# A change to a kernel

A Trainium2 kernel in raw Bass. Each change is traced through the code before it is run; then its result is given, and at the end why.

## The inputs

The reference program's inputs, by name, type and shape:

~~~text
L0_attn_hidden_states: float32 [1, 1024, 256]
L0_attn_ln1_w: float32 [256]
L0_attn_W_in: float32 [256, 770]
L0_attn_conv_w: float32 [4, 512]
L0_attn_conv_b: float32 [512]
L0_attn_dt_bias: float32 [2]
L0_attn_A_log: float32 [2]
L0_attn_D: float32 [2]
L0_attn_norm_w: float32 [256]
L0_attn_W_out: float32 [256, 256]
L0_attn_ln2_w: float32 [256]
L0_attn_w1: float32 [256, 1024]
L0_attn_w3: float32 [256, 1024]
L0_attn_w2: float32 [1024, 256]
L0_ffn_factors: float32 [8, 256, 256]
L0_ffn_bias: float32 [256]
L1_attn_W_Q: float32 [32, 256, 64]
L1_attn_W_K: float32 [8, 256, 64]
L1_attn_W_V: float32 [8, 256, 64]
L1_attn_W_O: float32 [8, 64, 256]
L1_ffn_gate_w: float32 [8, 256]
L1_ffn_w1: float32 [8, 704, 256]
L1_ffn_w3: float32 [8, 704, 256]
L1_ffn_w2: float32 [8, 256, 704]
~~~

## The kernel

This version passes the check below. Parts that the changes do not touch are left out, as marked.

~~~python
from contextlib import ExitStack
import numpy as np
import concourse.bass as bass
from concourse import mybir
F32 = mybir.dt.float32
BF16 = mybir.dt.bfloat16
I32 = mybir.dt.int32
U32 = mybir.dt.uint32
ALU = mybir.AluOpType
ACT = mybir.ActivationFunctionType
AX_X = mybir.AxisListType.X
P = 128
T = 1024
TT = T // P
D = 256
KD = D // P
GT = 4
GROUPS = TT // GT
GW = GT * P
EPS = 1e-5
# ... lines 21 to 27 left out
HEADS = 8
# ... lines 29 to 32 left out
E = 8
I = 704
IH = I // 2
IB = (I + P - 1) // P
# ... lines 37 to 51 stand in the diff
        def sem(name):
            return ctx.enter_context(nc.semaphore(name))
        def view(tensor, start, *dims):
            n = int(np.prod(dims))
            a = tensor[:, start:start + n]
            if len(dims) == 2:
                return a.rearrange("p (a b) -> p a b", a=dims[0])
            if len(dims) == 3:
                return a.rearrange("p (a b c) -> p a b c", a=dims[0], b=dims[1])
            return a
        early = sb("early", 2 * E * KD * I)
        mid = sb("mid", E * IB * D)
        at = 0
# ... lines 65 to 80 left out
        at = 0
# ... lines 82 to 91 left out
        state = view(mid, at, 2, H_SSD, P); at += 2 * H_SSD * P
        assert at <= E * IB * D
        qT = view(mid, 0, QB, T)
        kT = view(mid, QB * T, QB, T)
        v_sb = view(mid, 2 * QB * T, TT, QKV)
# ... lines 97 to 112 stand in the diff
        eaT = view(work, at, 2, IB, P); at += 2 * IB * P
        ey = view(work, at, 2, D); at += 2 * D
        assert at <= 7 * 1024
        cst = sb("cst", N_CONST)
        ident, le_m, gt_m, lt_m, ones = (cst[:, c:c + P] for c in (C_IDENT, C_LE, C_GT, C_LT, C_ONES))
        iota = cst[:, C_IOTA:C_IOTA + 24]
        small = sb("small", N_SMALL)
        bias_sb = sb("bias_sb", D)
        gate_t = sb("gate_sb", KD * E); gate_sb = view(gate_t, 0, KD, E)
        ident_b = sb("ident_b", P, BF16)
        neg_s = sb("neg_s", H_SSD * P, BF16)
        neg_a = sb("neg_a", P, BF16)
        stats_t = sb("stats", TT * 6); stats = view(stats_t, 0, TT, 6)
        mv_t = sb("mv", TT * 2); mv = view(mv_t, 0, TT, 2)
# ... lines 127 to 133 stand in the diff
        dec_t = sb("dec", 2 * TT * H_SSD)
        dec = view(dec_t, 0, 2, TT, H_SSD)
        nmax = sb("nmax", TT * HEADS)
# ... lines 137 to 150 stand in the diff
        s_small, s_const, s_win, s_mixw, s_ffnw = (sem(n) for n in (
            "small_loaded", "const_loaded", "win_loaded", "wout_loaded", "ffnw_loaded"))
# ... lines 153 to 159 stand in the diff
            "variance", "rstd", "normalised", "transposed", "feature_major"))
        s_var2, s_rstd2 = sem("variance2"), sem("rstd2")
        s_proj, s_evac, s_conv, s_xbc = (sem(n) for n in ("in_proj", "in_evac", "conv_tap", "conv_silu"))
        s_dtp, s_dtv, s_dta = sem("dt_proj"), sem("dt_vector"), sem("dt_scalar")
        s_decp, s_dec, s_dd = sem("decay_sum"), sem("decay_exp"), sem("decay_dt")
        s_ramp, s_front_tr, s_front_seg, s_front_g = (sem(n) for n in (
            "ramp", "chunk_transposed", "segments", "bc_product"))
        s_tok, s_exp, s_mt, s_ce, s_ddx = (sem(n) for n in ("chunk_tokens", "decays", "mt", "ce", "ddx"))
        s_y, s_st, s_state, s_yg, s_sq, s_ss = (sem(n) for n in (
            "y_sum", "state_sum", "state", "y_gated", "y_squared", "square_sum"))
        s_yv, s_yr = sem("y_variance"), sem("y_rstd")
        s_wn = sem("wout_scaled")
        s_mo, s_r2 = sem("mixer_out"), sem("mixer_residual")
        s_xr = sem("x_plus_residual")
        s_gu, s_sg, s_fa, s_fo, s_x1 = (sem(n) for n in (
            "ffn_gate_up", "ffn_silu", "ffn_act", "ffn_out", "x1"))
        s_fsum, s_wqsum = sem("factors_summed"), sem("wq_summed")
        s_xb, s_mx, s_x2 = sem("x_plus_bias"), sem("mixing"), sem("x2")
        s_qkv, s_qa, s_qd = sem("qkv"), sem("qkv_scalar"), sem("qkv_vector")
        s_sc, s_max, s_pr, s_pt, s_pT, s_pv = (sem(n) for n in (
# ... lines 180 to 194 stand in the diff
            g, j = divmod(q, 12)
            if j < 4:
                return qT[:, j, g * GW:(g + 1) * GW], float(DH) ** -0.5
            if j < 8:
# ... lines 199 to 201 left out
        PH_MIX, PH_FFN, PH_FAC, PH_ATT, PH_MOE = range(5)
        IN_FILLS = [(g, fb) for g in range(GROUPS) for fb in range(2, 6)] + [(g, fb) for g in range(GROUPS)
                                                                            for fb in range(2)]
        LAST = TILES_MAX - 1
        @block.sync
        def _(sp):
            xv = x_in.rearrange("(t p) d -> p t d", p=P)
            for g in range(GROUPS):
                sp.dma_start(x[:, g * GT:(g + 1) * GT, :], xv[:, g * GT:(g + 1) * GT, :]).then_inc(s_x[g], 16)
            sp.dma_start(win_sb, w_in.rearrange("(k p) n -> p k n", p=P)).then_inc(s_win, 16)
            sp.dma_start(wout_sb, w_out.rearrange("(k p) n -> p k n", p=P)).then_inc(s_mixw, 16)
            sp.dma_start(fac_sb, factors).then_inc(s_fac, 16)
            sp.dma_start(wq_sb, wq).then_inc(s_wq, 16)
            sp.dma_start(fw13, f_w13).then_inc(s_ffnw, 16)
# ... lines 216 to 224 stand in the diff
            sp.wait_ge(s_x1, TT)
            sp.dma_start(wo_sb, wo.rearrange("(c p) n -> p c n", p=P)).then_inc(s_wo, 16)
            sp.wait_ge(s_qa, GROUPS * 6)
            sp.wait_ge(s_qd, GROUPS * 6)
# ... lines 229 to 250 stand in the diff
            sp.wait_ge(s_out, TT * 16)
        @block.gpsimd
        def _(pool):
            n_pool = [0]
            def link(ins):
                n_pool[0] += 1
# ... lines 257 to 265 stand in the diff
                return a.unsqueeze(2).broadcast_to([P, H_SSD, P])
            def rstds(ph, g):
                pool.wait_ge(s_var, GROUPS * ph + g + 1)
                c = slice(g * GT, (g + 1) * GT)
                nc.gpsimd.tensor_tensor(rstd[:, c], veps[:, c], mhalf[:, c], ALU.pow).then_inc(s_rstd, 1)
                if ph == PH_MIX:
                    pool.wait_ge(s_var2, g + 1)
                    nc.gpsimd.tensor_tensor(rstd2[:, c], veps2[:, c], mhalf[:, c],
# ... lines 274 to 279 stand in the diff
            nc.gpsimd.tensor_scalar(fac_sb[:, 0], fac_sb[:, 0], float(1.0 / np.sqrt(RANK)), None,
                                    ALU.mult).then_inc(s_fsum, 1)
            for c in range(TT):
                b = c % 2
# ... lines 284 to 287 left out
                nc.gpsimd.tensor_tensor(by_head(ramp[:, b]), le_m.unsqueeze(1).broadcast_to([P, H_SSD, P]),
                                        along(dts[1][:, c, :]), ALU.mult).then_inc(s_ramp, 1)
# ... lines 290 to 295 left out
                if c < TT - 1:
                    nc.gpsimd.tensor_tensor(by_head(ddx[:, b]), tok[:, b, 0:P].unsqueeze(1).broadcast_to([P, H_SSD, P]),
                                            along(dts[2][:, c, :]), ALU.mult).then_inc(s_ddx, 1)
                if c > 0:
                    pool.wait_ge(s_exp, c + 1)
                    nc.gpsimd.tensor_tensor(by_head(ce[:, b]), cv[:, 2:4, c * P:(c + 1) * P],
                                            by_head(decays[:, b, 2 * P:]), ALU.mult).then_inc(s_ce, 1)
            pool.wait_ge(s_yv, 1)
            nc.gpsimd.tensor_tensor(rstd2[:, :], veps2[:, :], mhalf[:, :], ALU.pow).then_inc(s_yr, 1)
            for g in range(GROUPS):
                rstds(PH_FFN, g)
            for t in range(TT):
                pool.wait_ge(s_r2, t + 1)
                nc.gpsimd.tensor_tensor(x[:, t, :], x[:, t, :], xn[:, t, :], ALU.add).then_inc(s_xr, 1)
            pool.wait_ge(s_wq, 16)
            for r in range(1, QH):
                ins = nc.gpsimd.tensor_tensor(wq_sb[:, 0], wq_sb[:, 0], wq_sb[:, r], ALU.add)
                if r < QH - 1:
                    link(ins)
            ins.then_inc(s_wqsum, 1)
            pool.wait_ge(s_gate, 32)
            for g in range(GROUPS):
                rstds(PH_FAC, g)
# ... lines 319 to 343 stand in the diff
            def link(ins):
                n_act[0] += 1
                ins.then_inc(s_act, 1)
                act.wait_ge(s_act, n_act[0])
            def feature_major(ph, g, scale_col=None):
                act.wait_ge(s_tr, GROUPS * ph + g + 1)
                for k in range(KD):
                    dst = hT[:, k, g * GW:(g + 1) * GW]
                    if scale_col is None:
                        last = nc.scalar.copy(dst, ps[:, k, :])
                    else:
                        last = nc.scalar.activation(dst, ps[:, k, :], ACT.Copy,
                                                    scale=small[:, scale_col + k:scale_col + k + 1])
                last.then_inc(s_hT, 1)
            act.dma_start(cst[:, 0:P], const_in[:, 0:P]).then_inc(s_ident, 16)
            act.dma_start(small[:, :], small_in).then_inc(s_small, 16)
            act.dma_start(cst[:, P:], const_in[:, P:]).then_inc(s_const, 16)
# ... lines 361 to 364 left out
            def projected(q):
# ... lines 366 to 370 left out
                else:
                    c = fb - 2
                    nc.scalar.copy(xpad[:, c, TAPS - 1 + g * GW:TAPS - 1 + (g + 1) * GW], bank)
                    last = nc.scalar.activation(
                        cv[:, c, g * GW:(g + 1) * GW], bank, ACT.Identity,
                        scale=small[:, C_CONVW + 4 * c + 3:C_CONVW + 4 * c + 4],
                        bias=small[:, C_CONVB + c:C_CONVB + c + 1])
# ... lines 378 to 426 left out
            for q in range(0, GROUPS * 12, 2):
# ... lines 428 to 430 left out
                dst, scale = qkv_dst(q)
                nc.scalar.activation(dst, ps[:, 2 + q % 6, :], ACT.Copy, scale=scale).then_inc(s_qa, 1)
            def attend(u):
# ... lines 434 to 439 left out
                nc.scalar.activation(probs[u % 4][:, 0:w], src, ACT.Exp, bias=nmax[:, u:u + 1],
                                     accum_out=psums[:, u:u + 1]).then_inc(s_pr, 1)
            def probs_feature_major(u):
# ... lines 443 to 446 left out
                nc.scalar.copy(pT[u % 4][:, 0:w],
                               ps[:, 4:6, :].rearrange("p a b -> p (a b)")[:, 0:w]).then_inc(s_pT, 1)
            def z_feature_major(i):
                act.wait_ge(s_pv, (i + 1) * HEADS // 2)
# ... lines 451 to 467 stand in the diff
                nc.scalar.activation(eg, ps[:, 0:2, 0:IH], ACT.Silu).then_inc(s_esg, 1)
            def expert_aT(i, b):
                act.wait_ge(s_eat, i + 1)
                nc.scalar.copy(eaT[:, b, 0:4, :].rearrange("p a b -> p (a b)"), ps[:, 4, :]).then_inc(s_eaa, 1)
            def expert_y(i, b, first=False):
                act.wait_ge(s_ey, i + 1)
# ... lines 474 to 481 stand in the diff
                expert_aT(i, i)
                expert_silu(i + 1)
                expert_y(i, i, first=True)
            with act.Fori(1, LAST // 2) as j:
# ... lines 486 to 492 left out
        def _(dve):
            n_dve = [0]
            def link(ins):
                n_dve[0] += 1
                ins.then_inc(s_dve, 1)
                dve.wait_ge(s_dve, n_dve[0])
            V = nc.vector
            def variances(ph, src, g):
                for t in range(g * GT, (g + 1) * GT):
                    if ph == PH_FFN:
                        dve.wait_ge(s_r2, t + 1)
                    elif ph == PH_FAC:
# ... lines 505 to 512 stand in the diff
                    ins = V.bn_aggr(mv[:, t, :], stats[:, t, :])
                link(ins)
                c = slice(g * GT, (g + 1) * GT)
                if ph == PH_FFN:
                    link(V.tensor_tensor(veps2[:, c], mv[:, c, 0], mv[:, c, 0], ALU.mult))
                    V.scalar_tensor_tensor(veps[:, c], mv[:, c, 1], EPS, veps2[:, c], ALU.add,
                                           ALU.add).then_inc(s_var, 1)
                else:
                    V.tensor_scalar(veps[:, c], mv[:, c, 1], EPS, None, ALU.add).then_inc(s_var, 1)
            def normalise(ph, src, g):
                dve.wait_ge(s_rstd, GROUPS * ph + g + 1)
                for t in range(g * GT, (g + 1) * GT):
                    if ph > 0:
                        dve.wait_ge(s_tr, GROUPS * (ph - 1) + g + 1)
                    if ph == PH_FFN:
                        V.tensor_scalar(hh[:, t, :], src[:, t, :], rstd[:, t:t + 1], None,
                                        ALU.mult).then_inc(s_hh, 1)
                    else:
                        V.tensor_scalar(hh[:, t, :], src[:, t, :], mv[:, t, 0:1], rstd[:, t:t + 1],
                                        ALU.subtract, ALU.mult).then_inc(s_hh, 1)
# ... lines 533 to 535 left out
            for g in range(GROUPS):
                c = slice(g * GT, (g + 1) * GT)
                dve.wait_ge(s_rstd, g + 1)
                link(V.tensor_tensor(veps2[:, c], rstd[:, c], rstd[:, c], ALU.mult))
                link(V.tensor_tensor(veps2[:, c], veps2[:, c], mv[:, c, 1], ALU.mult))
                V.tensor_scalar(veps2[:, c], veps2[:, c], EPS, None, ALU.add).then_inc(s_var2, 1)
            for g in range(GROUPS):
# ... lines 543 to 545 left out
                for t in range(g * GT, (g + 1) * GT):
                    V.tensor_scalar(hh[:, t, :], x[:, t, :], mv[:, t, 0:1], rstd2[:, t:t + 1],
                                    ALU.subtract, ALU.mult).then_inc(s_hh, 1)
# ... lines 549 to 611 left out
            for c in range(TT):
# ... lines 613 to 625 left out
                for h in range(H_SSD):
                    ins = V.scalar_tensor_tensor(
# ... lines 628 to 671 left out
            for q in range(1, GROUPS * 12, 2):
                dve.wait_ge(s_qkv, q + 1)
                dst, scale = qkv_dst(q)
                V.tensor_scalar(dst, ps[:, 2 + q % 6, :], scale, None, ALU.mult).then_inc(s_qd, 1)
            def row_max(u):
# ... lines 677 to 679 left out
                V.tensor_reduce(nmax[:, u:u + 1], src, AX_X, ALU.max, negate=True).then_inc(s_max, 1)
            def normalised(u):
                w = (u // HEADS + 1) * P
                dve.wait_ge(s_pr, u + 1)
                V.reciprocal(pinv[:, u:u + 1], psums[:, u:u + 1]).then_inc(s_pinv, 1)
                dve.wait_ge(s_pinv, u + 1)
                V.tensor_scalar(probs[u % 4][:, 0:w], probs[u % 4][:, 0:w], pinv[:, u:u + 1], None,
                                ALU.mult).then_inc(s_pn, 1)
# ... lines 688 to 757 stand in the diff
                V.tensor_tensor(ea[:, b].rearrange("p (a c) -> p a c", a=2), eg, ps[:, 2:4, 0:IH],
                                ALU.mult).then_inc(s_ea, 1)
# ... lines 760 to 765 stand in the diff
                V.tensor_copy(eaT[0:ILAST, b, 5, :], ps[0:ILAST, 5, P:2 * P]).then_inc(s_ead, 1)
            expert_xT(0, 0)
            expert_xT(1, 1)
# ... lines 769 to 774 left out
            expert_xT(LAST, 0)
            expert_aT(LAST - 2, 0)
            expert_act(LAST - 1, 1)
            expert_aT(LAST - 1, 1)
# ... lines 779 to 788 stand in the diff
            mm = nc.tensor.matmul
            def transposes(ph, g):
                if ph or g:
                    pe.wait_ge(s_hT, GROUPS * ph + g)
                for t in range(g * GT, (g + 1) * GT):
                    pe.wait_ge(s_hh, TT * ph + t + 1)
                    for k in range(KD):
                        last = nc.tensor.transpose(ps[:, k, (t % GT) * P:(t % GT + 1) * P],
                                                   hh[:, t, k * P:(k + 1) * P], ident)
                last.then_inc(s_tr, 1)
# ... lines 799 to 801 left out
            pe.wait_ge(s_const, 16)
            pe.wait_ge(s_win, 16)
            for q, (g, fb) in enumerate(IN_FILLS):
                if q < 2 * CONV_BLOCKS and q % CONV_BLOCKS == 0:
                    pe.wait_ge(s_hT, g + 1)
# ... lines 807 to 821 left out
            mm(ps[:, 6, 16:32], ones, da, start=True, stop=True).then_inc(s_decp, 1)
# ... lines 823 to 844 left out
            def back(c):
# ... lines 846 to 941 left out
            pe.wait_ge(s_qa, GROUPS * 6)
            pe.wait_ge(s_qd, GROUPS * 6)
# ... lines 944 to 955 left out
            def probs_transposed(u):
# ... lines 957 to 960 left out
                for j in range(i + 1):
                    last = nc.tensor.transpose(ps[:, 4 + j // 4, (j % 4) * P:(j % 4 + 1) * P],
                                               probs[u % 4][:, j * P:(j + 1) * P], ident)
                last.then_inc(s_pt, 1)
            def attended(m):
# ... lines 966 to 972 stand in the diff
                        last = mm(ps[h * DH:(h + 1) * DH, 6 + i % 2, pair * P:(pair + 1) * P],
                                  v_sb[:, j, n * DH:(n + 1) * DH], pT[(2 * m + h) % 4][:, j * P:(j + 1) * P],
                                  start=(j == 0), stop=(j == i))
                last.then_inc(s_pv, 1)
            def attention_out(i):
                pe.wait_ge(s_zT, i + 1)
                for c in range(QB):
# ... lines 980 to 1008 stand in the diff
                    last = nc.tensor.transpose(ps[:, 7, k * P:(k + 1) * P], xs[:, b, k * P:(k + 1) * P], ident)
                last.then_inc(s_ext, 1)
            def expert_up(i, b):
                e = nc.tensor.value_load(eid[0:1, bass.ds(i, 1)], min_val=0, max_val=E - 1)
# ... lines 1013 to 1028 left out
            def expert_down(i, b, first=False):
# ... lines 1030 to 1032 left out
                if not first:
                    pe.wait_ge(s_eyc, i)
                we = ew2[:, bass.ds(e, 1), :].rearrange("p e (c n) -> p (e c) n", c=IB)
                for c in range(IB):
                    w = min(P, I - c * P)
# ... lines 1038 to 1044 stand in the diff
            expert_up(0, 0)
            pe.wait_ge(s_e2, (E + 1) * 16)
            def body(i, b, first=False):
                pe.wait_ge(s_exT, i + 2)
# ... lines 1049 to 1063 left out
def constants():
# ... lines 1065 to 1067 left out
    c[:, C_LE:C_LE + P] = r[:, None] <= r[None, :]
    c[:, C_GT:C_GT + P] = r[:, None] > r[None, :]
    c[:, C_LT:C_LT + P] = r[:, None] < r[None, :]
    c[:, C_ONES:C_ONES + P] = 1.0
# ... lines 1072 to 1077 stand in the diff
    from concourse.bass_utils import run_bass_kernel_spmd as run
    a = {k: np.asarray(v) for k, v in inputs.items()}
    def cols(v, n):
        return v.reshape(n, P).T
    def chunks(w):
        return w.reshape(w.shape[0] // P, P, w.shape[1]).transpose(1, 0, 2)
    small = np.concatenate(
# ... lines 1085 to 1088 left out
        axis=1)
# ... lines 1090 to 1121 left out
        args.append(nc.dram_tensor(name, v.shape, mybir.dt.from_np(v.dtype), kind="ExternalInput").ap())
# ... lines 1123 to 1126 left out
~~~

## The check

Each version is built for the chip and then run in the instruction-level simulator with its race detector on. The run must end, and the outputs must be finite and agree with the reference within bounds. A version can fail by a data race, a semaphore race, a deadlock, NaN or inf, wrong values, a read of memory that it has not written, or a refusal by the build. The simulator fills memory that was never written with NaN and refuses most reads of bytes that still belong to an earlier tile.

## Change 1, to the kernel above

~~~diff
--- before.py
+++ after.py
@@ -37,15 +37,18 @@
 ILAST = I - (IB - 1) * P
 TOP = 2
 TILES_MAX = TOP * T // P + E - 1
+SLOT_TILES = E * TT + 1
+SLOT_W = D + 2
 MASK = -1.0e30
 C_LN1, C_NORM, C_LN2, C_CONVW, C_CONVB, C_DTB, C_ALOG, C_D = 0, 2, 4, 6, 22, 26, 28, 30
 N_SMALL = 32
 C_IDENT, C_LE, C_GT, C_LT, C_ONES, C_NEGS, C_NEGA, C_IOTA = 0, 128, 256, 384, 512, 640, 768, 896
-N_CONST = C_IOTA + 24
+C_TOKEN = C_IOTA + 24
+N_CONST = C_TOKEN + TT + 1
 def build(nc, x_in, small_in, const_in, w_in, w_out, f_w13, f_w2, factors, ffn_bias, wq, wk, wv, wo,
           gate, m_w1, m_w3, m_w2, m_w2t, out):
-    slots_in = nc.dram_tensor("expert_in", [TILES_MAX * P, D], F32, kind="Internal").ap()
-    slots_out = nc.dram_tensor("expert_out", [TILES_MAX * P, D], F32, kind="Internal").ap()
+    slots_in = nc.dram_tensor("expert_in", [SLOT_TILES * P, SLOT_W], F32, kind="Internal").ap()
+    slots_out = nc.dram_tensor("expert_out", [TOP * T + P, D], F32, kind="Internal").ap()
     with ExitStack() as ctx:
         def sb(name, cols, dt=F32):
             return ctx.enter_context(nc.sbuf_tensor(name, [P, cols], dt))
@@ -97,16 +100,18 @@
         ew2 = view(mid, 0, E, IB * D)
         x_t = sb("x", TT * D); x = view(x_t, 0, TT, D)
         xn_t = sb("xn", TT * D); xn = view(xn_t, 0, TT, D)
-        hh_t = sb("hh", TT * D); hh = view(hh_t, 0, TT, D)
+        hh_t = sb("hh", TT * SLOT_W)
+        slot_rows = view(hh_t, 0, TT, SLOT_W); hh = slot_rows[:, :, 0:D]
         hT_t = sb("hT", KD * T); hT = view(hT_t, 0, KD, T)
         work = sb("work", 7 * 1024)
+        routed_T = view(hT_t, 1024, 2, KD * P)
         probs = [work[:, b * 1024:(b + 1) * 1024] for b in range(3)] + [hT_t[:, 0:1024]]
         pT = [work[:, 3072:4096], work[:, 4096:5120], xn_t[:, 0:1024], xn_t[:, 1024:2048]]
         zT = view(work, 5120, QB, P)
         wo_sb = view(work, 6144, QB, D)
         sgate = [view(work, 0, GW), view(work, GW, GW)]
         at = 0
-        xs = view(work, at, 2, D); at += 2 * D
+        xs = view(work, at, 2, SLOT_W); at += 2 * SLOT_W
         xsT = view(work, at, 2, KD, P); at += 2 * D
         eg = view(work, at, 2, IH); at += I
         ea = view(work, at, 2, I); at += 2 * I
@@ -127,7 +132,7 @@
         veps = sb("veps", TT); rstd = sb("rstd", TT)
         veps2 = sb("veps2", TT); rstd2 = sb("rstd2", TT)
         mhalf = sb("mhalf", TT)
-        zero = sb("zero", D)
+        pad = sb("pad", SLOT_W)
         dts_t = sb("dts", 10 * TT * H_SSD)
         dts = [view(dts_t, i * TT * H_SSD, TT, H_SSD) for i in range(10)]
         ea_log = sb("ea_log", H_SSD)
@@ -137,14 +142,23 @@
         psums = sb("psums", TT * HEADS)
         pinv = sb("pinv", TT * HEADS)
         rt_t = sb("rt", 8 * TT * E)
-        rt = [view(rt_t, i * TT * E, TT, E) for i in range(8)]
+        prob_e, top_v, chosen = (view(rt_t, i * TT * E, TT, E) for i in range(3))
+        onehot = view(rt_t, 3 * TT * E, TT, TOP, E)
+        slot_e = view(rt_t, 5 * TT * E, TT, TOP, E)
+        rank_e = view(rt_t, 7 * TT * E, TT, E)
+        base_e = view(dts_t, 0, TT + 1, E)
         rs_t = sb("rs", 12 * TT)
         rs = [rs_t[:, i * TT:(i + 1) * TT] for i in range(12)]
+        top_f = view(rs_t, 8 * TT, TT, TOP)
+        slot_f = view(rs_t, 10 * TT, TT, TOP)
         top_i_t = sb("top_i", TT * 8, U32); top_i = view(top_i_t, 0, TT, 8)
-        slot_i_t = sb("slot_i", TOP * TT, U32); slot_i = view(slot_i_t, 0, TOP, TT)
+        slot_i_t = sb("slot_i", TOP * TT, U32); slot_i = view(slot_i_t, 0, TT, TOP)
         ecmp = view(bias_sb, 0, 24, E)
-        eid_f = sb("eid_f", 24)
+        eid_f = bias_sb[:, 216:240]
         eid = sb("eid", 24, I32)
+        region = sb("region", 24, I32)
+        dest = top_i_t[:, 0:24]
+        dest_now = slot_i_t[:, 0:2]
         ps = ctx.enter_context(nc.psum_tensor("ps", [P, 8, 512], F32))
         s_x = [sem(f"x_loaded{g}") for g in range(GROUPS)]
         s_ident = sem("identity_loaded")
@@ -153,7 +167,7 @@
         s_fac, s_wq, s_kv, s_wo, s_gate = (sem(n) for n in (
             "factors_loaded", "wq_loaded", "kv_loaded", "wo_loaded", "gate_loaded"))
         s_e13, s_e2 = sem("expert_w13_loaded"), sem("expert_w2_loaded")
-        s_zeroed, s_zerodma = sem("zero_set"), sem("slots_cleared")
+        s_pad, s_padded = sem("pad_set"), sem("slots_padded")
         s_cbf = sem("bf16_constants")
         s_pool0 = sem("pool_constants")
         s_var, s_rstd, s_hh, s_tr, s_hT = (sem(n) for n in (
@@ -180,15 +194,17 @@
             "scores", "row_max", "exponentials", "probs_transposed", "pT", "attended"))
         s_pinv, s_pn = sem("sum_reciprocal"), sem("probs_normalised")
         s_zT, s_ao, s_x3 = sem("zT"), sem("attn_out"), sem("x3")
-        s_lg, s_rv, s_ra, s_cnt = sem("logits"), sem("router_vector"), sem("router_scalar"), sem("counts")
-        s_slots, s_scat = sem("slots"), sem("scattered")
+        s_rT, s_rTc, s_lg, s_lmax, s_lexp, s_chosen, s_cnt = (sem(n) for n in (
+            "routed_transposed", "routed_T", "logits", "logit_max", "logit_exp", "chosen", "counts"))
+        s_slots, s_scat, s_table, s_dest = sem("slots"), sem("scattered"), sem("tile_table"), sem("destinations")
+        s_dnow = sem("destinations_copied")
         s_xs = [sem(f"slot_tile_loaded{b}") for b in range(2)]
         s_ext, s_exT, s_eg, s_eu, s_esg, s_ea = (sem(n) for n in (
             "slot_tile_transposed", "slot_tile_T", "expert_gate", "expert_up", "expert_silu", "expert_act"))
         s_eat, s_eaa, s_ead, s_ey, s_eyc = (sem(n) for n in (
             "act_transposed", "act_T_scalar", "act_T_vector", "expert_y", "expert_y_copied"))
         s_eys = [sem(f"expert_y_stored{b}") for b in range(2)]
-        s_gath = sem("gathered")
+        s_back = [sem(f"expert_y_loaded{g}") for g in range(GROUPS)]
         s_fin, s_out = sem("final"), sem("stored")
         s_dve, s_act, s_pool = sem("vector_chain"), sem("scalar_chain"), sem("pool_chain")
         def qkv_dst(q):
@@ -216,9 +232,11 @@
             sp.dma_start(fw2, f_w2.rearrange("(f p) n -> p f n", p=P)).then_inc(s_ffnw, 16)
             sp.dma_start(bias_sb[:, :], ffn_bias).then_inc(s_gate, 16)
             sp.dma_start(gate_sb, gate).then_inc(s_gate, 16)
-            sp.wait_ge(s_zeroed, 1)
-            for i in range(TILES_MAX):
-                sp.dma_start(slots_in[i * P:(i + 1) * P, :], zero[:, :]).then_inc(s_zerodma, 16)
+            sp.wait_ge(s_pad, 1)
+            for e in range(E):
+                sp.dma_start(slots_in[e * T:(e + 1) * T, :].rearrange("(t p) w -> p t w", p=P),
+                             pad[:, :].unsqueeze(1).broadcast_to([P, TT, SLOT_W])).then_inc(s_padded, 16)
+            sp.dma_start(slots_in[E * T:, :], pad[:, :]).then_inc(s_padded, 16)
             sp.wait_ge(s_r2, TT)
             sp.dma_start(wk_sb, wk).then_inc(s_kv, 16)
             sp.dma_start(wv_sb, wv).then_inc(s_kv, 16)
@@ -229,22 +247,28 @@
             for e in range(E):
                 sp.dma_start(ew1[:, e], m_w1[:, e]).then_inc(s_e13, 16)
                 sp.dma_start(ew3[:, e], m_w3[:, e]).then_inc(s_e13, 16)
-            sp.wait_ge(s_x3, TT)
-            for e in range(E):
-                sp.dma_start(ew2[:, e, 0:(IB - 1) * D], m_w2[:, e]).then_inc(s_e2, 16)
-            sp.dma_start(mid[0:ILAST, :].rearrange("p (e r) -> p e r", e=E)[:, :, (IB - 1) * D:],
-                         m_w2t).then_inc(s_e2, 16)
             def load_slots(i, b):
-                sp.dma_start(xs[:, b], slots_in[bass.ts(i, P), :]).then_inc(s_xs[b], 16)
+                tile = nc.sync.value_load(region[0:1, bass.ds(i, 1)], min_val=0, max_val=SLOT_TILES - 1)
+                sp.dma_start(xs[:, b], slots_in[bass.ts(tile, P), :]).then_inc(s_xs[b], 16)
+            sp.wait_ge(s_table, 1)
             sp.wait_ge(s_scat, TOP * TT * 16)
             for b in range(2):
                 load_slots(b, b)
             with sp.Fori(0, LAST // 2 - 1) as j:
                 for b in range(2):
                     sp.wait_ge(s_ext, 2 * j + b + 1)
+                    sp.wait_ge(s_dest, 2 * j + b + 1)
                     load_slots(2 * j + b + 2, b)
             sp.wait_ge(s_ext, LAST - 1)
+            sp.wait_ge(s_dest, LAST - 1)
             load_slots(LAST, 0)
+            for b in range(2):
+                sp.wait_ge(s_eys[b], 16 * ((TILES_MAX + 1 - b) // 2))
+            back = slots_out[0:TOP * T, :].rearrange("(t p k) d -> p t k d", p=P, k=TOP)
+            for g in range(GROUPS):
+                c = slice(g * GT, (g + 1) * GT)
+                for k, dst in enumerate((xn, hh)):
+                    sp.dma_start(dst[:, c, :], back[:, c, k, :]).then_inc(s_back[g], 16)
             for t in range(TT):
                 sp.wait_ge(s_fin, t + 1)
                 sp.dma_start(out[t * P:(t + 1) * P, :], x[:, t, :]).then_inc(s_out, 16)
@@ -257,9 +281,10 @@
                 ins.then_inc(s_pool, 1)
                 pool.wait_ge(s_pool, n_pool[0])
             nc.gpsimd.memset(mhalf[:, :], -0.5).then_inc(s_pool0, 1)
-            nc.gpsimd.memset(zero[:, :], 0.0).then_inc(s_zeroed, 1)
             nc.gpsimd.memset(xpad[:, :, 0:TAPS - 1], 0.0).then_inc(s_pool0, 1)
             pool.wait_ge(s_pool0, 2)
+            nc.gpsimd.memset(pad[:, 0:D], 0.0)
+            nc.gpsimd.memset(pad[:, D + 1:], -1.0)
             def by_head(a):
                 return a.rearrange("p (h l) -> p h l", h=H_SSD)
             def along(a):
@@ -274,6 +299,8 @@
                                             ALU.pow).then_inc(s_rstd2, 1)
             for g in range(GROUPS):
                 rstds(PH_MIX, g)
+            pool.wait_ge(s_const, 16)
+            nc.gpsimd.tensor_copy(pad[:, D:D + 1], cst[:, C_TOKEN + TT:C_TOKEN + TT + 1]).then_inc(s_pad, 1)
             pool.wait_ge(s_fac, 16)
             for r in range(1, RANK):
                 link(nc.gpsimd.tensor_tensor(fac_sb[:, 0], fac_sb[:, 0], fac_sb[:, r], ALU.add))
@@ -319,25 +346,35 @@
                 for t in range(g * GT, (g + 1) * GT):
                     pool.wait_ge(s_hh, TT * PH_FAC + t + 1)
                     nc.gpsimd.tensor_tensor(x[:, t, :], x[:, t, :], bias_sb[:, :], ALU.add).then_inc(s_xb, 1)
-            for ph in (PH_ATT, PH_MOE):
-                for g in range(GROUPS):
-                    rstds(ph, g)
-            pool.wait_ge(s_zerodma, TILES_MAX * 16)
-            pool.wait_ge(s_slots, 1)
-            pool.wait_ge(s_hh, TT * PH_MOE + TT)
+            for g in range(GROUPS):
+                rstds(PH_ATT, g)
+            pool.wait_ge(s_padded, (E + 1) * 16)
             for t in range(TT):
+                pool.wait_ge(s_var, GROUPS * PH_MOE + t + 1)
+                nc.gpsimd.tensor_tensor(rstd[:, t:t + 1], veps[:, t:t + 1], mhalf[:, t:t + 1],
+                                        ALU.pow).then_inc(s_rstd, 1)
+                pool.wait_ge(s_slots, t + 1)
                 for k in range(TOP):
                     nc.gpsimd.indirect_dma_start(
-                        out=slots_in, out_offset=bass.IndirectOffsetOnAxis(ap=slot_i[:, k, t:t + 1], axis=0),
-                        in_=hh[:, t, :], in_offset=None).then_inc(s_scat, 16)
-            pool.wait_ge(s_scat, TOP * TT * 16)
-            for b in range(2):
-                pool.wait_ge(s_eys[b], 16 * ((TILES_MAX + 1 - b) // 2))
-            for t in range(TT):
-                for k, dst in enumerate((xn, hh)):
-                    nc.gpsimd.indirect_dma_start(
-                        out=dst[:, t, :], out_offset=None, in_=slots_out,
-                        in_offset=bass.IndirectOffsetOnAxis(ap=slot_i[:, k, t:t + 1], axis=0)).then_inc(s_gath, 16)
+                        out=slots_in, out_offset=bass.IndirectOffsetOnAxis(ap=slot_i[:, t, k:k + 1], axis=0),
+                        in_=slot_rows[:, t, :], in_offset=None).then_inc(s_scat, 16)
+            def return_rows(i, b, first=False):
+                pool.wait_ge(s_dest, i + 1)
+                if not first:
+                    pool.wait_ge(s_eys[b], 8 * (i - b))
+                nc.gpsimd.tensor_copy(dest_now[:, b:b + 1], dest[:, bass.ds(i, 1)]).then_inc(s_dnow, 1)
+                pool.wait_ge(s_dnow, i + 1)
+                pool.wait_ge(s_eyc, i + 1)
+                nc.gpsimd.memset(pad[:, 0:1], 0.0)
+                nc.gpsimd.indirect_dma_start(
+                    out=slots_out, out_offset=bass.IndirectOffsetOnAxis(ap=dest_now[:, b:b + 1], axis=0),
+                    in_=ey[:, b], in_offset=None).then_inc(s_eys[b], 16)
+            for i in range(2):
+                return_rows(i, i, first=True)
+            with pool.Fori(1, LAST // 2) as j:
+                for b in range(2):
+                    return_rows(2 * j + b, b)
+            return_rows(LAST, 0)
         @block.scalar
         def _(act):
             n_act = [0]
@@ -451,17 +488,32 @@
                 if i >= 1:
                     act.wait_ge(s_ao, i)
                 nc.scalar.copy(zT.rearrange("p a b -> p (a b)"), ps[:, 6 + i % 2, :]).then_inc(s_zT, 1)
-            for u in range(TT * HEADS + 5):
+            def routed_feature_major(i):
+                act.wait_ge(s_rT, i + 1)
+                if i >= 2:
+                    act.wait_ge(s_lg, i - 1)
+                nc.scalar.copy(routed_T[:, i % 2], ps[:, 6 + i % 2, 0:D]).then_inc(s_rTc, 1)
+            def logits_exp(i):
+                act.wait_ge(s_lmax, i + 1)
+                nc.scalar.activation(prob_e[:, i, :], ps[:, 6 + i % 2, D:D + E], ACT.Exp, bias=rs[0][:, i:i + 1],
+                                     accum_out=rs[1][:, i:i + 1]).then_inc(s_lexp, 1)
+            for u in range((TT + 1) * HEADS + 5):
+                if u >= 2 * HEADS and u % HEADS == 0:
+                    routed_feature_major(u // HEADS - 2)
+                if u >= 2 * HEADS and u % HEADS == 2:
+                    logits_exp(u // HEADS - 2)
                 if 3 <= u < TT * HEADS + 3:
                     probs_feature_major(u - 3)
                 if u < TT * HEADS:
                     attend(u)
-                if u >= HEADS and u % HEADS == 4:
+                if HEADS <= u < (TT + 1) * HEADS and u % HEADS == 4:
                     z_feature_major(u // HEADS - 1)
-            for g in range(GROUPS):
-                feature_major(PH_MOE, g)
-            act.wait_ge(s_rv, 1)
-            nc.scalar.activation(rt[1], rt[0], ACT.Exp).then_inc(s_ra, 1)
+                if u == (TT + 1) * HEADS - 1:
+                    act.wait_ge(s_x3, TT)
+                    for e in range(E):
+                        act.dma_start(ew2[:, e, 0:(IB - 1) * D], m_w2[:, e]).then_inc(s_e2, 16)
+                    act.dma_start(mid[0:ILAST, :].rearrange("p (e r) -> p e r", e=E)[:, :, (IB - 1) * D:],
+                                  m_w2t).then_inc(s_e2, 16)
             def expert_silu(i):
                 act.wait_ge(s_eg, i + 1)
                 act.wait_ge(s_ea, i)
@@ -474,8 +526,6 @@
                 if not first:
                     act.wait_ge(s_eys[b], 8 * (i - b))
                 nc.scalar.copy(ey[:, b], ps[:, 6, 0:D]).then_inc(s_eyc, 1)
-                act.wait_ge(s_eyc, i + 1)
-                act.dma_start(slots_out[bass.ts(i, P), :], ey[:, b]).then_inc(s_eys[b], 16)
             act.wait_ge(s_eg, 1)
             nc.scalar.activation(eg, ps[:, 0:2, 0:IH], ACT.Silu).then_inc(s_esg, 1)
             for i in range(2):
@@ -505,8 +555,6 @@
                         dve.wait_ge(s_x1, t + 1)
                     elif ph == PH_ATT:
                         dve.wait_ge(s_x2, t + 1)
-                    elif ph == PH_MOE:
-                        dve.wait_ge(s_x3, t + 1)
                     ins = V.bn_stats(stats[:, t, :], src[:, t, :])
                 link(ins)
                 for t in range(g * GT, (g + 1) * GT):
@@ -688,70 +736,80 @@
             def add_attention(i):
                 dve.wait_ge(s_ao, i + 1)
                 V.tensor_tensor(x[:, i, :], x[:, i, :], ps[:, 6 + i % 2, 0:D], ALU.add).then_inc(s_x3, 1)
-            for u in range(TT * HEADS + 7):
+            iota_e = iota[:, 0:E].unsqueeze(1).broadcast_to([P, TOP, E])
+            def route_variance(t):
+                dve.wait_ge(s_x3, t + 1)
+                link(V.bn_stats(stats[:, t, :], x[:, t, :]))
+                link(V.bn_aggr(mv[:, t, :], stats[:, t, :]))
+                V.tensor_scalar(veps[:, t:t + 1], mv[:, t, 1:2], EPS, None, ALU.add).then_inc(s_var, 1)
+            def route_normalise(t):
+                dve.wait_ge(s_rstd, GROUPS * PH_MOE + t + 1)
+                V.tensor_scalar(hh[:, t, :], x[:, t, :], mv[:, t, 0:1], rstd[:, t:t + 1],
+                                ALU.subtract, ALU.mult).then_inc(s_hh, 1)
+            def route_max(t):
+                dve.wait_ge(s_lg, t + 1)
+                V.tensor_reduce(rs[0][:, t:t + 1], ps[:, 6 + t % 2, D:D + E], AX_X, ALU.max,
+                                negate=True).then_inc(s_lmax, 1)
+            def route_choice(t):
+                dve.wait_ge(s_lexp, t + 1)
+                link(V.reciprocal(rs[2][:, t:t + 1], rs[1][:, t:t + 1]))
+                link(V.tensor_scalar(prob_e[:, t, :], prob_e[:, t, :], rs[2][:, t:t + 1], None, ALU.mult))
+                link(V.max(top_v[:, t, :], prob_e[:, t, :]))
+                link(V.max_index(top_i[:, t, :], top_v[:, t, :], prob_e[:, t, :]))
+                link(V.tensor_copy(top_f[:, t, :], top_i[:, t, 0:TOP]))
+                link(V.tensor_tensor(onehot[:, t], iota_e, top_f[:, t, :].unsqueeze(2).broadcast_to([P, TOP, E]),
+                                     ALU.is_equal))
+                V.tensor_tensor(chosen[:, t, :], onehot[:, t, 0, :], onehot[:, t, 1, :],
+                                ALU.add).then_inc(s_chosen, 1)
+                V.tensor_copy(slot_rows[:, t, D:D + 1], cst[:, C_TOKEN + t:C_TOKEN + t + 1])
+                V.tensor_copy(slot_rows[:, t, D + 1:], top_f[:, t, 0:1])
+            def route_slots(t):
+                dve.wait_ge(s_cnt, t + 1)
+                before = ps[:, 6 + t % 2, D + E:D + 2 * E]
+                totals = ps[:, 6 + t % 2, D + 2 * E:D + 3 * E]
+                V.tensor_tensor(rank_e[:, t, :], base_e[:, t, :], before, ALU.add)
+                link(V.tensor_tensor(base_e[:, t + 1, :], base_e[:, t, :], totals, ALU.add))
+                link(V.tensor_tensor(slot_e[:, t], onehot[:, t],
+                                     rank_e[:, t, :].unsqueeze(1).broadcast_to([P, TOP, E]), ALU.mult))
+                link(V.tensor_reduce(slot_f[:, t, :], slot_e[:, t], AX_X, ALU.add))
+                V.tensor_copy(slot_i[:, t, :], slot_f[:, t, :]).then_inc(s_slots, 1)
+            link(V.tensor_scalar(base_e[:, 0, :], iota[:, 0:E], float(T), None, ALU.mult))
+            for u in range((TT + 1) * HEADS + 5):
                 if u < TT * HEADS:
                     row_max(u)
                 if 1 <= u < TT * HEADS + 1:
                     normalised(u - 1)
-                if u >= HEADS and u % HEADS == 6:
+                if HEADS <= u < (TT + 1) * HEADS and u % HEADS == 5:
                     add_attention(u // HEADS - 1)
-            for g in range(GROUPS):
-                variances(PH_MOE, x, g)
-            for g in range(GROUPS):
-                normalise(PH_MOE, x, g)
-            dve.wait_ge(s_lg, 1)
-            logits = ps[:, 2, 0:TT * E].rearrange("p (t e) -> p t e", e=E)
-            def over_e(a):
-                return a.unsqueeze(2).broadcast_to([P, TT, E])
-            link(V.tensor_reduce(rs[0], logits, AX_X, ALU.max))
-            V.tensor_tensor(rt[0], logits, over_e(rs[0]), ALU.subtract).then_inc(s_rv, 1)
-            dve.wait_ge(s_ra, 1)
-            link(V.tensor_reduce(rs[1], rt[1], AX_X, ALU.add))
-            link(V.reciprocal(rs[2], rs[1]))
-            link(V.tensor_tensor(rt[1], rt[1], over_e(rs[2]), ALU.mult))
-            for t in range(TT):
-                ins = V.max(rt[2][:, t, :], rt[1][:, t, :])
-            link(ins)
-            for t in range(TT):
-                ins = V.max_index(top_i[:, t, :], rt[2][:, t, :], rt[1][:, t, :])
-            link(ins)
-            iota_e = iota[:, 0:E].unsqueeze(1).broadcast_to([P, TT, E])
+                    route_variance(u // HEADS - 1)
+                if HEADS <= u < (TT + 1) * HEADS and u % HEADS == 6:
+                    route_normalise(u // HEADS - 1)
+                if u >= 2 * HEADS and u % HEADS == 1:
+                    route_max(u // HEADS - 2)
+                if u >= 2 * HEADS and u % HEADS == 2:
+                    route_choice(u // HEADS - 2)
+                if u >= 2 * HEADS and u % HEADS == 4:
+                    route_slots(u // HEADS - 2)
+            link(V.tensor_scalar(rs[8], iota[:, 0:E], float(P), None, ALU.mult))
+            link(V.scalar_tensor_tensor(rs[9], iota[:, 0:E], -float(T), base_e[:, TT, :], ALU.mult, ALU.add))
+            link(V.tensor_tensor(prob_e, rs[9].unsqueeze(2).broadcast_to([P, E, TT]),
+                                 rs[8].unsqueeze(1).broadcast_to([P, E, TT]), ALU.is_gt))
+            link(V.tensor_reduce(rs[9], prob_e, AX_X, ALU.add))
+            link(V.tensor_tensor_scan(rs[8], cst[:, C_ONES:C_ONES + E], rs[9], 0.0, ALU.mult, ALU.add))
+            link(V.tensor_tensor(ecmp, iota.unsqueeze(2).broadcast_to([P, 24, E]),
+                                 rs[8].unsqueeze(1).broadcast_to([P, 24, E]), ALU.is_ge))
+            link(V.tensor_reduce(eid_f, ecmp, AX_X, ALU.add))
+            link(V.tensor_tensor(ecmp, ecmp, rs[9].unsqueeze(1).broadcast_to([P, 24, E]), ALU.mult))
+            first_tile = bias_sb[:, 192:216]
+            link(V.tensor_reduce(first_tile, ecmp, AX_X, ALU.add))
+            link(V.scalar_tensor_tensor(first_tile, eid_f, float(TT), first_tile, ALU.mult, ALU.subtract))
+            link(V.tensor_tensor(first_tile, first_tile, iota, ALU.add))
+            V.tensor_scalar(region[:, :], first_tile, float(SLOT_TILES - 1), None, ALU.min)
+            V.tensor_scalar(eid[:, :], eid_f, float(E - 1), None, ALU.min).then_inc(s_table, 1)
+            link(V.tensor_tensor(rs[3], top_v[:, :, 0], top_v[:, :, 1], ALU.add))
+            link(V.reciprocal(rs[4], rs[3]))
             for k in range(TOP):
-                V.tensor_copy(rs[3 + k], top_i[:, :, k])
-            link(V.tensor_tensor(rs[5], rt[2][:, :, 0], rt[2][:, :, 1], ALU.add))
-            for k in range(TOP):
-                ins = V.tensor_tensor(rt[3 + k], iota_e, over_e(rs[3 + k]), ALU.is_equal)
-            link(ins)
-            V.tensor_tensor(rt[5], rt[3], rt[4], ALU.add).then_inc(s_rv, 1)
-            link(V.reciprocal(rs[6], rs[5]))
-            for k in range(TOP):
-                V.tensor_tensor(rs[7 + k], rt[2][:, :, k], rs[6], ALU.mult)
-            dve.wait_ge(s_cnt, 1)
-            before = ps[:, 3, 0:TT * E].rearrange("p (t e) -> p t e", e=E)
-            totals = ps[:, 3, TT * E:2 * TT * E].rearrange("p (t e) -> p t e", e=E)
-            link(V.memset(rt[6][:, 0, :], 0.0))
-            for t in range(1, TT):
-                link(V.tensor_tensor(rt[6][:, t, :], rt[6][:, t - 1, :], totals[:, t - 1, :], ALU.add))
-            link(V.tensor_tensor(rs[9], rt[6][:, TT - 1, :], totals[:, TT - 1, :], ALU.add))
-            link(V.tensor_scalar(rs[10], iota[:, 0:E], float(P), None, ALU.mult))
-            link(V.tensor_tensor(rt[7], rs[9].unsqueeze(2).broadcast_to([P, E, TT]),
-                                 rs[10].unsqueeze(1).broadcast_to([P, E, TT]), ALU.is_gt))
-            link(V.tensor_reduce(rs[9], rt[7], AX_X, ALU.add))
-            link(V.tensor_tensor_scan(rs[10], cst[:, C_ONES:C_ONES + E], rs[9], 0.0, ALU.mult, ALU.add))
-            link(V.tensor_tensor(rs[9], rs[10], rs[9], ALU.subtract))
-            link(V.tensor_scalar(rs[9], rs[9], float(P), None, ALU.mult))
-            link(V.tensor_tensor(rt[6], rt[6], rs[9].unsqueeze(1).broadcast_to([P, TT, E]), ALU.add))
-            link(V.tensor_tensor(rt[6], rt[6], before, ALU.add))
-            for k in range(TOP):
-                link(V.tensor_tensor(rt[7], rt[3 + k], rt[6], ALU.mult))
-                link(V.tensor_reduce(rs[3 + k], rt[7], AX_X, ALU.add))
-            for k in range(TOP):
-                ins = V.tensor_copy(slot_i[:, k, :], rs[3 + k])
-            ins.then_inc(s_slots, 1)
-            link(V.tensor_tensor(ecmp, iota.unsqueeze(2).broadcast_to([P, 24, E]),
-                                 rs[10].unsqueeze(1).broadcast_to([P, 24, E]), ALU.is_ge))
-            link(V.tensor_reduce(eid_f[:, :], ecmp, AX_X, ALU.add))
-            V.tensor_scalar(eid[:, :], eid_f[:, :], float(E - 1), None, ALU.min).then_inc(s_slots, 1)
+                V.tensor_tensor(rs[5 + k], top_v[:, :, k], rs[4], ALU.mult)
             def expert_act(i, b):
                 dve.wait_ge(s_esg, i + 1)
                 dve.wait_ge(s_eu, i + 1)
@@ -760,6 +818,8 @@
             def expert_xT(i, b):
                 dve.wait_ge(s_ext, i + 1)
                 V.tensor_copy(xsT[:, b].rearrange("p a b -> p (a b)"), ps[:, 7, 0:D]).then_inc(s_exT, 1)
+                V.tensor_scalar(dest[:, bass.ds(i, 1)], xs[:, b, D + 1:], eid_f[:, bass.ds(i, 1)], xs[:, b, D:D + 1],
+                                ALU.not_equal, ALU.add).then_inc(s_dest, 1)
             def expert_aT(i, b):
                 dve.wait_ge(s_eat, i + 1)
                 V.tensor_copy(eaT[:, b, 4, :], ps[:, 5, 0:P])
@@ -779,10 +839,10 @@
             expert_act(LAST, 0)
             expert_aT(LAST, 0)
             for t in range(TT):
-                dve.wait_ge(s_gath, TOP * TT * 16)
-                link(V.scalar_tensor_tensor(x[:, t, :], xn[:, t, :], rs[7][:, t:t + 1], x[:, t, :],
+                dve.wait_ge(s_back[t // GT], TOP * 16)
+                link(V.scalar_tensor_tensor(x[:, t, :], xn[:, t, :], rs[5][:, t:t + 1], x[:, t, :],
                                             ALU.mult, ALU.add))
-                V.scalar_tensor_tensor(x[:, t, :], hh[:, t, :], rs[8][:, t:t + 1], x[:, t, :],
+                V.scalar_tensor_tensor(x[:, t, :], hh[:, t, :], rs[6][:, t:t + 1], x[:, t, :],
                                        ALU.mult, ALU.add).then_inc(s_fin, 1)
         @block.tensor
         def _(pe):
@@ -966,7 +1026,7 @@
                 i, pair = divmod(m, HEADS // 2)
                 pe.wait_ge(s_pT, 2 * m + 2)
                 if pair == 0 and i >= 2:
-                    pe.wait_ge(s_x3, i - 1)
+                    pe.wait_ge(s_slots, i - 1)
                 for j in range(i + 1):
                     for h in range(2):
                         n = 2 * pair + h
@@ -980,29 +1040,37 @@
                     last = mm(ps[:, 6 + i % 2, 0:D], zT[:, c, :], wo_sb[:, c, :], start=(c == 0), stop=(c == QB - 1))
                 last.then_inc(s_ao, 1)
             pe.wait_ge(s_wo, 16)
-            for u in range(TT * HEADS + 7):
+            def route_transposed(i):
+                pe.wait_ge(s_hh, TT * PH_MOE + i + 1)
+                for k in range(KD):
+                    last = nc.tensor.transpose(ps[:, 6 + i % 2, k * P:(k + 1) * P], hh[:, i, k * P:(k + 1) * P], ident)
+                last.then_inc(s_rT, 1)
+            def route_logits(i):
+                pe.wait_ge(s_rTc, i + 1)
+                for k in range(KD):
+                    last = mm(ps[:, 6 + i % 2, D:D + E], routed_T[:, i % 2, k * P:(k + 1) * P], gate_sb[:, k, :],
+                              start=(k == 0), stop=(k == KD - 1))
+                last.then_inc(s_lg, 1)
+            def route_counts(i):
+                pe.wait_ge(s_chosen, i + 1)
+                mm(ps[:, 6 + i % 2, D + E:D + 2 * E], lt_m, chosen[:, i, :], start=True, stop=True)
+                mm(ps[:, 6 + i % 2, D + 2 * E:D + 3 * E], ones, chosen[:, i, :], start=True, stop=True).then_inc(s_cnt, 1)
+            pe.wait_ge(s_gate, 32)
+            for u in range((TT + 1) * HEADS + 4):
                 if u < TT * HEADS:
                     scores(u)
                 if 3 <= u < TT * HEADS + 3:
                     probs_transposed(u - 3)
-                if u >= HEADS and u % HEADS == 6:
+                if HEADS <= u < (TT + 1) * HEADS and u % HEADS == 5:
                     attention_out(u // HEADS - 1)
+                if HEADS <= u < (TT + 1) * HEADS and u % HEADS == 7:
+                    route_transposed(u // HEADS - 1)
+                if u >= 2 * HEADS and u % HEADS == 0:
+                    route_logits(u // HEADS - 2)
+                if u >= 2 * HEADS and u % HEADS == 3:
+                    route_counts(u // HEADS - 2)
                 if 4 <= u < TT * HEADS + 4 and u % 2:
                     attended((u - 4) // 2)
-            for g in range(GROUPS):
-                transposes(PH_MOE, g)
-            pe.wait_ge(s_gate, 32)
-            for t in range(TT):
-                if t % GT == 0:
-                    pe.wait_ge(s_hT, GROUPS * PH_MOE + t // GT + 1)
-                for k in range(KD):
-                    last = mm(ps[:, 2, t * E:(t + 1) * E], hT[:, k, t * P:(t + 1) * P], gate_sb[:, k, :],
-                              start=(k == 0), stop=(k == KD - 1))
-            last.then_inc(s_lg, 1)
-            pe.wait_ge(s_rv, 2)
-            chosen = rt_t[:, 5 * TT * E:6 * TT * E]
-            mm(ps[:, 3, 0:TT * E], lt_m, chosen, start=True, stop=True)
-            mm(ps[:, 3, TT * E:2 * TT * E], ones, chosen, start=True, stop=True).then_inc(s_cnt, 1)
             def expert_x(i, b):
                 pe.wait_ge(s_xs[b], 8 * (i - b) + 16)
                 for k in range(KD):
@@ -1038,7 +1106,7 @@
                     last = mm(ps[:, 6, 0:D], eaT[0:w, b, c, :], we[0:w, c, :], start=(c == 0), stop=(c == IB - 1))
                 last.then_inc(s_ey, 1)
             pe.wait_ge(s_e13, 2 * E * 16)
-            pe.wait_ge(s_slots, 2)
+            pe.wait_ge(s_table, 1)
             expert_x(0, 0)
             pe.wait_ge(s_exT, 1)
             expert_x(1, 1)
@@ -1072,6 +1140,8 @@
     c[:, C_NEGS:C_NEGS + P] = np.where(r[None, :] < r[:, None], MASK, 0.0)
     c[:, C_NEGA:C_NEGA + P] = np.where(r[None, :] > r[:, None], MASK, 0.0)
     c[:, C_IOTA:C_IOTA + 24] = np.arange(24)[None, :]
+    c[:, C_TOKEN:C_TOKEN + TT] = TOP * (np.arange(TT)[None, :] * P + r[:, None])
+    c[:, C_TOKEN + TT] = TOP * T - 1 + r
     return c
 def kernel(**inputs):
     import concourse.bacc as bacc
~~~

### Trace

1. The hunks, in order.
   - Constants: `SLOT_TILES` = 65, `SLOT_W` = 258, `N_CONST` = 929; `slots_in` is [8320, 258] and `slots_out` [2176, 256].
   - Views: `hh` becomes columns 0:256 of 258-wide `slot_rows`; `routed_T` is at `hT_t` 1024:1536; `xs` is wider. `zero` becomes `pad`. Router views land on `rt_t`, `rs_t`, `dts_t`, `bias_sb`; `dest` is on `top_i_t`, `dest_now` on `slot_i_t`; `region` is new.
   - Semaphores are renamed and added.
   - Sync: nine pad DMAs, loads through `region`, and direct return loads on `s_back`.
   - GpSimd: pad fill, per-tile rstd and scatter, and `return_rows`.
   - Scalar: routing copies and exponentials, and the `ew2` loads; the store of `ey` is removed.
   - Vector and Tensor: per-tile routing inside the attention loop on banks 6 and 7, then the tile table, `dest` and the final sum.

2. SBUF is near the limit, so bytes are added. `early` 90112, `mid` 49152, `x`, `xn` and `hT` 24576, `hh` 8256, `work` 28672: 200768. `cst` 3716 gives 204484. With `H_SSD` = 2, the width of `cv[:, 2:4]`, the small tensors from `small` to `region` add 8176. The total is 212660, against about 208 KiB (212992) usable by the Trainium skill's SBUF page. It fits narrowly; per-tensor rounding is not printed. Before, the total was 212552. `work` holds 516+512+704+1408+1536+512 = 5188, below 7168.

3. Who writes `pad`? Two memsets cover 0:256 and column 257, then the copy of column 256 increments `s_pad`. The copy waits for `s_const`. Each Q7 core runs its own share in order, so completion of the copy on all eight cores covers the memsets. The DMAs wait for `s_pad`, and scatters wait for `(E + 1) * 16` = 144 on `s_padded`, exactly nine DMAs. Regions e*1024 to e*1024+1023 and 8192 to 8319 cover all 8320 rows.

4. Do the phase counts hold? Four phases with two groups leave `s_var` and `s_rstd` at 8, and `GROUPS * PH_MOE + t + 1` starts at 9. `s_hh` starts at 32, as the old MoE wait also assumed.

5. Can the attention loops deadlock? For i = 0: PE's last `attended` is at u = 11, act's zT at 12, PE's output at 13, Vector's add and variance at 13, normalise at 14, PE's transposes at 15, act's copy and PE's logits at 16, max at 17, exp and choice at 18, counts at 19, slots at 20. PE's `attended` for i = 2 begins at u = 21 and waits for `s_slots` 1. At u = 18 act runs `logits_exp` before `attend(18)`, while Vector's `row_max(18)` and `normalised(17)` need earlier work only. GpSimd's rstd for t = 1 follows `s_slots` 1, from u = 20; normalise(1) is at u = 22. At the end, i = 7: transposes 71, logits 72, max 73, exp 74, counts 75 (PE's range is 76), slots 76 (Vector's range is 77). Act's `s_x3` wait at u = 71 needs u = 69. No cycle appears.

6. Banks 6 and 7: could two engines touch one together? Within tile i every step waits on the prior engine: `s_hh` after the add, `s_rTc` before logits, `s_lexp` before the choice, `s_chosen` before counts, `s_cnt` before slots. Tile i+1 is in the other bank. `s_slots, i - 1` frees the bank for i. The matmul groups sharing a bank and quadrant run one after another, so a `start` clears no open group.

7. Are slot values right? `base_e` begins at e*1024; `lt_m` gives the sum over k < m, `ones` the totals. After tile 7, base minus e*1024 is the count; comparison with 0, 128, ... gives tile counts. For tile i, `first_tile` = 8*eid - start + i. Past the end eid is 8, giving at least 64, clamped to tile 64, the pad tile. `base_e` takes 72 of 160 columns of `dts_t`, whose users belong to the mixer.

8. `dest` is (expert != eid) + 2*token, hence 2*token + k. Pad rows give 1 + 2047 + p = 2048 + p, at most 2175, inside 2176. All 2048 real rows are returned, so the return load reads written rows. `eid_f` sits at columns 216:240, clear of `ecmp` (0:192) and `first_tile` (192:216), and is linked.

9. Aliases: `dest_now` overwrites `slot_i[:, 0]`, and GpSimd's own `s_scat` wait is gone. Could the scatter still be reading? GpSimd waits for `s_dest`, which follows `s_ext`, `s_xs` and SP's `s_scat` wait of 256, so that closes. `dest` on `top_i_t` is written by Vector after its last linked read. `xs` is reloaded only after both `s_ext` and `s_dest`. `xn`, carrying `pT`, and `hh` are reloaded after all expert tiles.

10. `return_rows`: i = 0, 1, then j = 1..10 gives 2..21, then 22. Buffer reuse waits for 8*(i - b), for i = 22, 176 = 11 stores, tiles 0 to 20. `ey` is reused by act under the same count. SP waits for 192 and 176, which matches 12 and 11. The memset of `pad[:, 0:1]` touches bytes nobody reads any more.

11. Do two returns write the same DRAM row? Tiles 20 and 21, if both pad-only, write rows 2048 to 2175. The wait before tile 21 covers only buffer 1, and `s_eyc` says nothing of tile 20's store. The Trainium skill's DMA page says two DMAs on one queue are not ordered by it. These writes are unordered, but the rows are never read, so no value depends on it. Whether the detector resolves indirect rows is not shown: the sixteen scatters into `slots_in` also run without waits between them, though on distinct rows. This stays open.

12. Operand legality: the dynamic `eid_f` scalar and `xs` scalar are both fp32, so they have the same dtype, as the Vector page requires of two pointer scalars. GpSimd touches no PSUM in the new lines. The DMAs name no PSUM.

13. Weighing: the counts, aliases and schedule close. The riskiest new access is the overwrite of `slot_i` by `dest_now`, closed by the `s_scat` wait behind `s_dest`. The remaining doubt is the shared spill rows of step 11, a possible data race; the space margin comes next. The forecast is a pass, with a data race as the likeliest alternative.

Verdict before the run: it passes the check (chance of passing: 66 in 100).

### Result

The version failed with a data race.

~~~text
RaceCondition: Single-core race (core 0)
WRITE(expert_out) without proper synchronization with prior op WRITE(expert_out) that updates expert_y_stored1 to 160, but this WRITE only waited on expert_y_stored1 >= 144. Both are SDMA packets (numbered per (queue, engine) ring, over the whole run, in the order their producers registered them): prior is packet #35 on SWDGE queue 0 (qPoolDynamic) engine 8; current is packet #36 on SWDGE queue 0 (qPoolDynamic) engine 8: same ring (engine 8), but no packet from #35 up to (not including) #36 carries DMB or WB, and a bit on the later packet itself orders nothing before it. Remedy: DMB or WB on t [cut]
Prior Instruction I-499 :  PL DMACopy out=[dt.float32@expert_out_set:[[256, 2176], [1, 256]]] in=[dt.float32@work_set+4932:[[7168, 128], [1, 256]], dt.uint32@slot_i_set+1:[[16, 128], [1, 1]], R[Pool_last_index_497]] queue=qPoolDynamic mode=Copy oob_is_err=True cce_op=AluOpType.bypass single_packet=False ant_dge_precooked=False  update:S[expert_y_stored1]+=16
Current Instruction I-484 :  PL DMACopy out=[dt.float32@expert_out_set:[[256, 2176], [1, 256]]] in=[dt.float32@work_set+4676:[[7168, 128], [1, 256]], dt.uint32@slot_i_set:[[16, 128], [1, 1]], R[Pool_last_index_482]] queue=qPoolDynamic mode=Copy oob_is_err=True cce_op=AluOpType.bypass single_packet=False ant_dge_precooked=False  update:S[expert_y_stored0]+=16
~~~

## Trying a fix

Step 11 found this fault. Prior I-499 brings `expert_y_stored1` to 160, so it is tile 19; current I-484 stores tile 20 from buffer 0, having seen only 144. Both write spill rows of `expert_out`. Each return must wait for its predecessor's store. The remedy text is cut.

~~~diff
--- before.py
+++ after.py
@@ -361,6 +361,6 @@
             def return_rows(i, b, first=False):
                 pool.wait_ge(s_dest, i + 1)
-                if not first:
-                    pool.wait_ge(s_eys[b], 8 * (i - b))
+                if not first or i > 0:
+                    pool.wait_ge(s_eys[1 - b], 8 * (i + b))
                 nc.gpsimd.tensor_copy(dest_now[:, b:b + 1], dest[:, bass.ds(i, 1)]).then_inc(s_dnow, 1)
                 pool.wait_ge(s_dnow, i + 1)
~~~

Tile 20 now waits for 160 on buffer 1, tile 21 for 176 on buffer 0, tile 1 for 16; tile 0 skips the wait. The preceding call's wait equals the removed `8 * (i - b)`, so `dest_now` reuse stays covered. A completed store depends on no later tile, so no cycle arises. No space is added. What remains is a second fault behind the race, in tiles 21 and 22, the return loads or the values. Chance of passing: 85 in 100.

The patched version passed the check.

The pass confirms that ordering each scatter after the previous tile's store ends the reported race; it was not run on a chip. The order is real, so the patch cures the fault. It gives up the overlap between neighbouring scatters, also where their rows differ. "Each return must wait for its predecessor's store" is too strong: separate spill rows for the two buffers would do too, since each buffer's own stores were already ordered.

## Why change 1 failed

The Trainium skill's DMA page supplies the rule: one queue does not order two DMAs that run on it, and the ordering that an author has is the completion semaphore. The check fails unordered writes to the same bytes, read later or not.

The kernel before the change stored each tile to rows of its own, `slots_out[bass.ts(i, P), :]`, so a wait per buffer was enough.

On a chip this pair would do no harm: the return loads read only `slots_out[0:TOP * T, :]`, so rows from 2048 up are never read.

The trace in hindsight. Step 11 found the mechanism and then set it aside with "the rows are never read, so no value depends on it", and step 13, which kept a data race as the likeliest alternative, still forecast a pass.

Its other doubt, "Whether the detector resolves indirect rows is not shown", gave no support either. If rows are resolved, the shared spill rows conflict; if they are not, the unordered scatters into `slots_in` conflict as well. In the patched version those scatters are still unordered among themselves and the check passes, which fits a detector that tells distinct rows apart.

Step 11 also looked only at wholly padded tiles. A partial tile sends its padding on partition p to row 2048 + p too, so a partial tile next to a padded one collides, and the first conflict can come one tile before the pair that the step named.

To carry over. When padding rows are scattered to a shared spill area and the completion semaphore is split per buffer, check that a store waits for the other buffer's previous store, or that each buffer spills to rows of its own. Rows that nobody reads still make a data race under this check.
